# A change to a kernel

A Trainium2 kernel in raw Bass. Each change is traced through the code before it is run; then its result is given, and at the end why.

## The inputs

From the reference program:

~~~python
kernel_name = 'mk_conv_preact_d4_conv_nchw16_29c659'
~~~

The reference program's inputs, by name, type and shape:

~~~text
x: float32 [1, 16, 2048, 2048]
L0_conv_weights: float32 [15, 16, 16]
L0_conv_bias: float32 [15]
L1_conv_weights: float32 [15, 16, 16]
L1_conv_bias: float32 [15]
L2_conv_weights: float32 [15, 16, 16]
L2_conv_bias: float32 [15]
L3_conv_weights: float32 [15, 16, 16]
L3_conv_bias: float32 [15]
~~~

## The kernel

This version passes the check below. Parts that the changes do not touch are left out, as marked.

~~~python
from contextlib import ExitStack
import numpy as np
import concourse.bass as bass
from concourse import mybir
LAYERS = 4
CH = 16
BLK = 128
PAIR = 2 * CH
SUB = 4
RANGE = 64
WROWS = 2
WIDE = PAIR * WROWS
COLS = BLK // WIDE
CHUNKS = RANGE // WROWS
REGIONS = CHUNKS // COLS
BANK_REGIONS = 4
SUMS = 20
TWO = 2 * WIDE + 1
VW = CHUNKS // 2 * TWO
ROWS = 6 * CH
FEATS = 5 * CH
EPS = 1e-5
V_SLOTS = 4
U_, V_, E_, B_, P_, Q_ = (slice(CH * k, CH * k + CH) for k in range(6))
(D_DIA, D_GAM, D_TRACE, D_RHO, D_TOTAL, R_DIA, SWAP, R_GAM, SAME, S_DIA, S_GAM, ALL_TRACE, R_RHO, S_RHO,
 ALL_TOTAL) = range(15)
def pair_tiles(n):
    return [(r, J) for r in range(n // RANGE) for J in range(r * RANGE // BLK, n // BLK)]
def strips(n):
    groups = n // SUB
    out = [[(0, 0, 0, n)]]
    for q in range(1, groups // 2):
        out.append([(0, q, SUB * q, n - SUB * q), (n - SUB * q, groups - q, n - SUB * q, SUB * q)])
    return out + [[(0, groups // 2, n // 2, n // 2)]]
def lay_out(x):
    n = x.shape[2]
    x = x[0]
    xt = np.ascontiguousarray(x.transpose(0, 2, 1))
    tiles = pair_tiles(n)
    v = np.zeros((len(tiles), BLK, CHUNKS // 2, TWO), np.float32)
    v[:, :, :, WIDE] = 1.0
    row, col = np.arange(RANGE)[:, None], np.arange(BLK)[None]
    for t, (r, J) in enumerate(tiles):
        rows, cols = slice(r * RANGE, (r + 1) * RANGE), slice(J * BLK, (J + 1) * BLK)
        for h, a in enumerate((x, xt)):
            blk = a[:, rows, cols]
            if r * RANGE // BLK == J:
                i, j = row + r * RANGE, col + J * BLK
                blk = np.where((i <= j if h == 0 else i < j)[None], blk, np.float32(0))
            blk = blk.reshape(CH, CHUNKS // 2, 2, WROWS, BLK).transpose(4, 1, 2, 0, 3)
            for k in range(2):
                at = k * (WIDE + 1) + h * CH * WROWS
                v[t, :, :, at:at + CH * WROWS] = blk[:, :, k].reshape(BLK, CHUNKS // 2, CH * WROWS)
    z = np.zeros((len(strips(n)), 2, CH, SUB, n), np.float32)
    for q, strip in enumerate(strips(n)):
        for at, g, j, width in strip:
# ... lines 57 to 59 left out
def as_units(z):
    count, _, n = z.shape
    twos = z[:count - 1].reshape(count // 2, 2, BLK, n).transpose(0, 2, 1, 3)
    return np.ascontiguousarray(twos).reshape(count // 2, BLK, 2 * n), np.ascontiguousarray(z[count - 1, :, 0:n // 2])
# ... lines 64 to 72 left out
        for at, g, j, width in strip:
# ... lines 74 to 79 left out
def constants(n):
    eye = np.eye
    part = np.arange(BLK)
    half, chan_of, sub_of = part // (CH * SUB), part // SUB % CH, part % SUB
    v_half, v_chan = part % WIDE // (CH * WROWS), part // WROWS % CH
    v_sub = part // WIDE * WROWS + part % WROWS
    sign = np.where(half == 0, 1., -1.)
    v_sign = np.where(v_half == 0, 1., -1.)
    r, o = np.arange(ROWS)[:, None], np.arange(ROWS)[None]
# ... lines 89 to 92 left out
    own_chan = (chan_of[:, None] == np.arange(CH)).astype(np.float64)
    def gram_place(first, weight):
        m = np.zeros((BLK, FEATS))
        m[:, first:first + CH] = (v_chan[:, None] == np.arange(CH)) * weight[:, None] / (2. * n * n)
        return m
    def channel_spread(first, weight):
        m = np.zeros((FEATS, BLK))
        m[first:first + CH] = own_chan.T * weight / 2
        return m
# ... lines 102 to 126 left out
    where, at = {}, 0
# ... lines 128 to 133 left out
def build(nc, n, v, twos, half, dia, dia_pair, weights, biases, const_f32, twos_out, half_out, out_dia, where):
    F32 = mybir.dt.float32
    ALU, ACT, AX = mybir.AluOpType, mybir.ActivationFunctionType, mybir.AxisListType
    nb = n // BLK
    nr = n // RANGE
    groups = n // SUB
    per_block = BLK // SUB
    tiles = pair_tiles(n)
    last_of_range = {r: t for t, (r, J) in enumerate(tiles)}
    todo = strips(n)
    half_strip = len(todo) - 1
    units = [(2 * d, 2 * d + 1) for d in range(half_strip // 2)]
    units.insert(4, (half_strip,))
    order = [(u, k, q) for u, unit in enumerate(units) for k, q in enumerate(unit)]
    BANK = min(512, n)
# ... lines 149 to 151 left out
    with ctx:
        def sb(name, shape, dt=F32):
            return ctx.enter_context(nc.sbuf_tensor(name, shape, dt))
        def sem(name):
            return ctx.enter_context(nc.semaphore(name))
        Z_OWN = 17
        early = sb("early", [BLK, V_SLOTS * VW])
        ring_own = sb("ring_own", [BLK, Z_OWN, n])
        vbuf = early[:, :].rearrange("p (s w) -> p s w", s=V_SLOTS)
# ... lines 161 to 163 left out
        after = min(V_SLOTS * VW // n, 8) // 2
        reuse = after - 1
        TWOS = own_twos + after
# ... lines 167 to 169 left out
        def home(u):
            if units[u] == (half_strip,):
                return half_buf, TWOS, 0
            d = units[u][0] // 2
            return two_buf[d % TWOS], d % TWOS, d // TWOS
        def strip_buf(u, k):
            return home(u)[0] if units[u] == (half_strip,) else home(u)[0][:, k * n:(k + 1) * n]
        const = sb("const", [BLK, const_f32.shape[1]])
        col_sum = sb("col_sum", [BLK, nb, PAIR])
        part_sum = sb("part_sum", [BLK, SUMS, PAIR])
        row_sum = sb("row_sum", [BLK, groups])
        row_term = row_sum
        stage_buf = sb("stage", [BLK, max(2 * REGIONS * WIDE, n, nb * FEATS + SUB * BLK)])
        stage = stage_buf[:, 0:2 * REGIONS * WIDE].rearrange("p (s m w) -> p s m w", s=2, m=REGIONS)
        f1s = stage_buf[:, 0:nb * FEATS].rearrange("p (b f) -> p b f", f=FEATS)
        coef_s = stage_buf[0:FEATS, nb * FEATS:nb * FEATS + SUB * BLK].rearrange("f (a m) -> f a m", a=SUB)
        col_term = stage_buf[:, 0:n]
        gram_all = sb("gram_all", [BLK, REGIONS, max(WIDE, 48)])
# ... lines 188 to 193 left out
        bias_sb = sb("bias_sb", [1, LAYERS, 15])
        beta = sb("beta", [1, LAYERS])
        step_m = sb("step_m", [97, LAYERS, ROWS])
        step_mean = sb("step_mean", [97, LAYERS, ROWS])
# ... lines 198 to 215 left out
        wsize = LAYERS * 6 * ROWS
        place_size = 2 * wsize + 4 * LAYERS * CH
        early_size = place_size + LAYERS * 15 * CH + 2 * nb * FEATS + LAYERS * ROWS
        early_slots = -(-early_size // n)
        early_use = ring_own[:, Z_OWN - early_slots:, :].rearrange("p s w -> p (s w)")
        place_buf = early_use[0:CH, 0:place_size]
        at = place_size + LAYERS * 15 * CH
        wt = early_use[0:CH, place_size:at].rearrange("p (l k o) -> p l k o", l=LAYERS, k=15)
        dia2 = early_use[:, at:at + nb * FEATS].rearrange("p (b f) -> p b f", f=FEATS)
        dia2s = early_use[:, at + nb * FEATS:at + 2 * nb * FEATS].rearrange("p (b f) -> p b f", f=FEATS)
        brow = early_use[0:1, at + 2 * nb * FEATS:early_size].rearrange("p (l r) -> p l r", l=LAYERS)
        place = [place_buf[:, m * wsize:(m + 1) * wsize].rearrange("p (l r o) -> p l r o", l=LAYERS, r=6)
                 for m in range(2)]
        wtmp = place_buf[:, 2 * wsize:place_size].rearrange("p (k l o) -> p k l o", k=4, l=LAYERS)
        ps = ctx.enter_context(nc.psum_tensor("ps", [BLK, 8, 512], F32))
        def regions(r):
            half = ps[:, r % 2 * 4:r % 2 * 4 + 4, 0:BANK_REGIONS * (WIDE + 2)]
            return half.rearrange("p b (m w) -> p b m w", m=BANK_REGIONS)
        dia_acc = ps[0:FEATS, 0, 512 - FEATS:512]
        def c(name):
            rows, at, width = where[name]
            return const[0:rows, at:at + width]
        ident, sub = c("ident"), c("sub")
        def by_channel(s):
            slot = vbuf[:, s]
            return bass.AP(slot.tensor, slot.offset, [list(slot.ap[0]), [WROWS, PAIR], [TWO, CHUNKS // 2],
                                                      [WIDE + 1, 2], [1, WROWS]])
        v_in = [sem(f"v_in{s}") for s in range(V_SLOTS)]
        z_in = [sem(f"z_in{s}") for s in range(TWOS + 1)]
        z_out = [sem(f"z_out{s}") for s in range(TWOS + 1)]
        const_in, dia_loaded, weights_in = sem("const_in"), sem("dia_loaded"), sem("weights_in")
        dia_scaled, dia_multiplied, dia_cov_done = sem("dia_scaled"), sem("dia_multiplied"), sem("dia_cov_done")
        gram_done, summed, sum_added = sem("gram_done"), sem("summed"), sem("sum_added")
        gram_staged, sums_taken, gram_added = sem("gram_staged"), sem("sums_taken"), sem("gram_added")
        place_done, matrices_in, beta_done = sem("place_done"), sem("matrices_in"), sem("beta_done")
        pool_own, dve_own = sem("pool_own"), sem("dve_own")
        to_pe, from_pe = sem("to_pe"), sem("from_pe")
# ... lines 253 to 258 left out
        def _(sp):
            def load(u):
                buf, s, _ = home(u)
                sp.dma_start(buf, half if s == TWOS else twos[units[u][0] // 2]).then_inc(z_in[s], 16)
            for t in range(len(tiles)):
                if t >= V_SLOTS:
                    sp.wait_ge(gram_done, t - V_SLOTS + 1)
                    sp.wait_ge(summed, t - V_SLOTS + 1)
                sp.dma_start(vbuf[:, t % V_SLOTS], v[t]).then_inc(v_in[t % V_SLOTS], 16)
                if t == V_SLOTS - 1:
                    for layer in range(LAYERS):
                        sp.dma_start(wt[:, layer], weights[layer].rearrange("k c o -> c k o")).then_inc(weights_in, 16)
                        sp.dma_start(bias_sb[:, layer],
                                     biases[layer].rearrange("(z k) -> z k", z=1)).then_inc(weights_in, 16)
                    sp.dma_start(const[:, :], const_f32).then_inc(const_in, 16)
                    sp.dma_start(dia2[:, :, :], dia_pair).then_inc(dia_loaded, 16)
                    sp.dma_start(dia_in[:, :, :], dia).then_inc(dia_loaded, 16)
                if t == len(tiles) // 2:
                    sp.wait_ge(place_done, 1)
                    for m, dst in enumerate((step_m, step_mean)):
                        for rb in range(6):
                            sp.dma_start(dst[rb * CH:(rb + 1) * CH], place[m][:, :, rb, :]).then_inc(matrices_in, 16)
                    sp.wait_ge(beta_done, 1)
                    sp.dma_start(step_mean[96:97], brow[:, :, :]).then_inc(matrices_in, 16)
            sp.wait_ge(matrices_in, 16 * 13)
            sp.wait_ge(dia_cov_done, 1)
            for u in range(own_twos + 1):
                load(u)
            sp.wait_ge(gram_done, len(tiles))
            sp.wait_ge(summed, len(tiles))
            for u in range(own_twos + 1, len(units)):
                _, s, turn = home(u)
                if turn == 0 and s >= own_twos + reuse:
                    sp.wait_ge(col_term_done, 1)
                    sp.wait_ge(row_term_done, 1)
                    sp.wait_ge(dia_ready, 1)
                if turn:
                    sp.wait_ge(z_out[s], 16 * turn)
                load(u)
            for s in range(TWOS):
                sp.wait_ge(z_out[s], 16 * len(range(s, half_strip // 2, TWOS)))
            sp.wait_ge(z_out[TWOS], 16)
            sp.wait_ge(dia_out, 16 * 4)
        @block.gpsimd
        def _(pool):
            own = [0]
            def link(ins):
                own[0] += 1
                ins.then_inc(pool_own, 1)
                pool.wait_ge(pool_own, own[0])
            def add_gram(r):
                pool.wait_ge(gram_staged, r + 1)
                if r:
                    pool.wait_ge(gram_added, r)
                nc.gpsimd.tensor_tensor(gram_all[:, :, 0:WIDE], gram_all[:, :, 0:WIDE], stage[:, r % 2],
                                        ALU.add).then_inc(gram_added, 1)
            link(nc.gpsimd.memset(gram_all[:, :, :], 0.0))
            link(nc.gpsimd.memset(col_sum[:, :, :], 0.0))
            pool.wait_ge(weights_in, 16 * 2 * LAYERS)
            coefs, mean_coefs = place
            def w(k):
                return wt[:, :, k, :]
            def put(dst, a, b, op=ALU.add):
                link(nc.gpsimd.tensor_tensor(dst, a, b, op))
            def neg(dst, a):
                link(nc.gpsimd.tensor_scalar(dst, a, -1.0, None, ALU.mult))
            link(nc.gpsimd.memset(coefs, 0.0))
            link(nc.gpsimd.memset(mean_coefs, 0.0))
            UR, VR, ER, BR, PR, QR = range(6)
# ... lines 328 to 355 left out
            mb = mean_coefs
            def more(rb, cols, a, op=ALU.add):
                put(mb[:, :, rb, cols], mb[:, :, rb, cols], a, op)
            for rb, r, s_ in ((UR, R_RHO, S_RHO), (VR, R_GAM, S_GAM), (ER, R_DIA, S_DIA)):
# ... lines 360 to 374 left out
            own[0] += 1
            nc.gpsimd.tensor_tensor(mb[:, :, BR, E_], mb[:, :, BR, E_], td, ALU.subtract).then_inc(pool_own, 1)
            pool.wait_ge(pool_own, own[0])
            nc.gpsimd.memset(col[:, 7:8], 0.0).then_inc(place_done, 1)
            for t, (r, J) in enumerate(tiles):
                pool.wait_ge(summed, t + 1)
                if t:
                    pool.wait_ge(sum_added, t)
                nc.gpsimd.tensor_tensor(col_sum[:, J], col_sum[:, J], part_sum[:, t % SUMS], ALU.add).then_inc(sum_added, 1)
                if last_of_range[r] == t and r:
                    add_gram(r - 1)
            add_gram(nr - 1)
        @block.scalar
        def _(act):
            for r in range(nr):
                act.wait_ge(gram_done, last_of_range[r] + 1)
                if r >= 2:
                    act.wait_ge(gram_added, r - 1)
                nc.scalar.activation(stage[:, r % 2].rearrange("p (b m) w -> p b m w", m=BANK_REGIONS),
                                     regions(r)[:, :, :, 1:1 + WIDE], ACT.Copy).then_inc(gram_staged, 1)
                for k in range(COLS):
                    lanes = slice(k * WIDE, (k + 1) * WIDE)
                    at = 0 if k % 2 else WIDE + 1
                    last = nc.scalar.activation(
                        row_sum[lanes, r * REGIONS:(r + 1) * REGIONS].rearrange("p (b m) -> p b m", m=BANK_REGIONS),
                        regions(r)[lanes, :, :, at], ACT.Copy)
                last.then_inc(sums_taken, 1)
                if r == 1:
                    act.wait_ge(dia_multiplied, 1)
                    nc.scalar.activation(dia_cov[:, :], dia_acc, ACT.Copy).then_inc(dia_cov_done, 1)
            def root(layer):
                act.wait_ge(root_in, layer + 1)
                nc.scalar.activation(col[:, 4:5], col[:, 3:4], ACT.Sqrt).then_inc(root_out, 1)
            root(0)
            act.wait_ge(f2_ready, 1)
            for b in range(banks):
                last = nc.scalar.activation(f2[:, b * BANK:(b + 1) * BANK], ps[0:FEATS, 4 + b, 0:BANK], ACT.Copy)
            last.then_inc(f2_done, 1)
            for layer in range(1, LAYERS):
                root(layer)
            act.wait_ge(terms_ready, 2)
            nc.scalar.activation(col_term[:, :].rearrange("p (b w) -> p b w", b=banks),
                                 ps[:, 4:4 + banks, 0:BANK], ACT.Copy).then_inc(col_term_done, 1)
            for p, (u, k, q) in enumerate(order):
                buf, s, _ = home(u)
                if k == len(units[u]) - 1:
                    act.wait_ge(finished, p + 1)
                    act.dma_start(half_out if s == TWOS else twos_out[units[u][0] // 2], buf).then_inc(z_out[s], 16)
                if q == half_strip:
                    act.wait_ge(dia_taken, 1)
                    for m in range(4):
                        act.dma_start(out_dia[m], dia_sb[32 * m:32 * m + CH, :]).then_inc(dia_out, 16)
        @block.vector
        def _(dve):
            own = [0]
            def link(ins):
                own[0] += 1
                ins.then_inc(dve_own, 1)
                dve.wait_ge(dve_own, own[0])
            tt = nc.vector.tensor_tensor
            for t in range(len(tiles)):
                s = t % V_SLOTS
                dve.wait_ge(v_in[s], 16 * (t // V_SLOTS + 1))
                if t >= SUMS:
                    dve.wait_ge(sum_added, t - SUMS + 1)
                nc.vector.tensor_reduce(part_sum[:, t % SUMS], by_channel(s), AX.XYZ, ALU.add).then_inc(summed, 1)
                if t == 4:
                    dve.wait_ge(const_in, 16)
                    dve.wait_ge(dia_loaded, 32)
                    tt(dia2s[:, :, :], dia2[:, :, :], c("dia_scale").unsqueeze(1).to_broadcast([BLK, nb, FEATS]),
                       ALU.mult).then_inc(dia_scaled, 1)
                if t == 8:
                    dve.wait_ge(weights_in, 16 * 2 * LAYERS)
                    link(nc.vector.tensor_reduce(beta[:, :], bias_sb[:, :, :], AX.X, ALU.add))
                    link(nc.vector.memset(brow[:, :, :], 0.0))
                    nc.vector.tensor_copy(brow[:, :, 0:4 * CH],
                                          beta[:, :].unsqueeze(2).to_broadcast([1, LAYERS, 4 * CH])).then_inc(beta_done, 1)
                    link(nc.vector.memset(rs[:, :, :], 0.0))
                    link(nc.vector.memset(normed[:, :], 0.0))
                    nc.vector.memset(normed[96:97, FEATS:FEATS + 1], 1.0)
                    nc.vector.memset(m80[:, :, :], 0.0)
                    link(nc.vector.memset(mean_row[:, :], 0.0))
            dve.wait_ge(sum_added, len(tiles))
            dve.wait_ge(gram_done, len(tiles))
            dve.wait_ge(sums_taken, nr)
            dve.wait_ge(matrices_in, 16 * 13)
            tt(spread, row_sum[:, :].unsqueeze(2).to_broadcast([BLK, groups, SUB]),
               c("v_sub").unsqueeze(1).to_broadcast([BLK, groups, SUB]), ALU.mult).then_inc(to_pe, 1)
            nc.vector.tensor_copy(f1[:, :, 2 * CH:3 * CH], dia_in[:, :, :])
            dve.wait_ge(gram_added, nr)
            link(nc.vector.tensor_reduce(gram[:, :], gram_all[:, :, 0:WIDE].rearrange("p m w -> p w m"), AX.X, ALU.add))
            g3 = gram[:, :].rearrange("p (c a) -> p c a", a=WROWS)
            nc.vector.memset(ones, 1.0)
# ... lines 468 to 471 left out
            tt(rs[:, 1, 4 * CH:], gram_own[:, 0:CH], gram_own[:, CH:], ALU.subtract)
            dve.wait_ge(from_pe, 1)
            by_row = ps[:, 0, 0:nb * PAIR].rearrange("p (b c) -> p b c", c=PAIR)
            tt(f1[:, :, 0:CH], col_sum[:, :, CH:], by_row[:, :, 0:CH], ALU.add)
            link(tt(f1[:, :, CH:2 * CH], col_sum[:, :, 0:CH], by_row[:, :, CH:], ALU.add))
            nc.vector.tensor_scalar(f1[:, :, 0:2 * CH], f1[:, :, 0:2 * CH], 1.0 / n, None, ALU.mult).then_inc(to_pe, 1)
            dve.wait_ge(to_pe, 2)
            dve.wait_ge(from_pe, 2)
            link(nc.vector.tensor_copy(means[:, :], ps[:, 2, 0:3 * CH]))
            for k in range(2):
# ... lines 482 to 493 left out
            link(nc.vector.tensor_copy(state_t[:, :], c("state_t")))
            dve.wait_ge(from_pe, 3)
            link(nc.vector.tensor_copy(state[:, FEATS:], ps[0:ROWS, 0, 0:1]))
            link(nc.vector.tensor_copy(m_col[:, :], ps[0:FEATS, 0, 1:2]))
            dve.wait_ge(dia_cov_done, 1)
            link(tt(phi[:, :], ps[0:FEATS, 3, 0:FEATS], dia_cov[:, :], ALU.add))
            tt(phi[:, :], phi[:, :], c("blocks"), ALU.mult).then_inc(to_pe, 1)
            pe_in, pe_out = 4, 3
            for layer in range(LAYERS):
                dve.wait_ge(from_pe, pe_out + 1)
                link(tt(col[:, 0:1], state[:, FEATS:], ps[0:ROWS, 0, 0:1], ALU.subtract))
                link(tt(col[:, 1:2], col[:, 0:1], col[:, 0:1], ALU.mult))
                link(tt(prod[:, :], state[:, 0:FEATS], ps[0:ROWS, 1, 0:FEATS], ALU.mult))
                nc.vector.tensor_reduce(col[:, 2:3], prod[:, :], AX.X, ALU.add).then_inc(to_pe, 1)
                dve.wait_ge(from_pe, pe_out + 2)
                nc.vector.tensor_scalar(col[:, 3:4], ps[0:ROWS, 2, 0:1], EPS, None, ALU.add).then_inc(root_in, 1)
                dve.wait_ge(root_out, layer + 1)
                link(nc.vector.reciprocal(col[:, 5:6], col[:, 4:5]))
                link(tt(col[:, 2:3], col[:, 5:6], col[:, 5:6], ALU.mult))
# ... lines 513 to 516 left out
                tt(normed[0:ROWS, FEATS:], col[:, 0:1], col[:, 5:6], ALU.mult).then_inc(to_pe, 1)
                dve.wait_ge(from_pe, pe_out + 3)
                tt(state[:, :], state[:, :], ps[0:ROWS, 3, 0:FEATS + 1], ALU.add)
                tt(mean_row[:, :], mean_row[:, :], ps[0:1, 2, 256:256 + ROWS], ALU.add)
                tt(state_t[:, :], state_t[:, :], ps[0:FEATS, 0, 256:256 + ROWS], ALU.add).then_inc(to_pe, 1)
                pe_in, pe_out = pe_in + 3, pe_out + 3
            dve.wait_ge(to_pe, pe_in)
            tt(coef[:, 2], state_t[:, V_], state_t[:, P_], ALU.subtract)
            link(tt(coef[:, 3], state_t[:, U_], state_t[:, P_], ALU.subtract))
# ... lines 526 to 528 left out
            for h in range(2):
                nc.vector.tensor_copy(by_half[:, h], coef[:, h].unsqueeze(2).to_broadcast([FEATS, CH, SUB]))
                for a in range(SUB):
                    tt(coef_s[:, a].rearrange("f (h c a) -> f h c a", h=2, a=SUB)[:, h],
                       coef[:, 1 - h].unsqueeze(2).to_broadcast([FEATS, CH, SUB]),
                       c("own_sub")[0:FEATS, a * SUB:(a + 1) * SUB].unsqueeze(1).to_broadcast([FEATS, CH, SUB]), ALU.mult)
            dve.wait_ge(from_pe, pe_out + 1)
            link(tt(krow[:, :], mean_row[:, U_], ps[0:1, 2, 0:CH], ALU.subtract))
            nc.vector.tensor_copy(k_col[:, 0], krow[:, :].unsqueeze(2).to_broadcast([1, CH, SUB]))
            nc.vector.tensor_copy(k_row[:, 1], krow[:, :].unsqueeze(2).to_broadcast([1, CH, SUB]))
            tt(mixer[:, :, :], ps[:, 0, 0:PAIR].unsqueeze(2).to_broadcast([BLK, PAIR, SUB]),
               sub.unsqueeze(1).to_broadcast([BLK, PAIR, SUB]), ALU.mult).then_inc(to_pe, 1)
            dve.wait_ge(terms_ready, 1)
            nc.vector.tensor_copy(row_term[:, :], ps[:, 3, 0:groups]).then_inc(row_term_done, 1)
            dve.wait_ge(row_term_done, 1)
            dve.wait_ge(col_term_done, 1)
            for p, (u, k, q) in enumerate(order):
                buf, first = strip_buf(u, k), 4 * (p % 2)
                acc = ps[:, first:first + banks, 0:BANK]
                dve.wait_ge(mixed, p + 1)
                for at, g, j, width in todo[q]:
                    done = 0
# ... lines 551 to 568 left out
                if q == half_strip:
                    dve.wait_ge(dia_ready, 1)
                    for m in range(4):
                        last = nc.vector.tensor_copy(dia_sb[32 * m:32 * m + CH, :],
                                                     ps[32 * m:32 * m + CH, first + 3, 0:quarter])
                    last.then_inc(dia_taken, 1)
        @block.tensor
        def _(pe):
            mm = nc.tensor.matmul
            for t, (r, J) in enumerate(tiles):
                s = t % V_SLOTS
                opens = t == 0 or tiles[t - 1][0] != r
                closes = last_of_range[r] == t
                if opens and r >= 2:
                    pe.wait_ge(gram_staged, r - 1)
                    pe.wait_ge(sums_taken, r - 1)
                if opens and r == 2:
                    pe.wait_ge(dia_scaled, 1)
                    for b in range(nb):
                        last = mm(dia_acc, dia2s[:, b], dia2[:, b], start=b == 0, stop=b == nb - 1)
                    last.then_inc(dia_multiplied, 1)
                    pe.wait_ge(dia_cov_done, 1)
                pe.wait_ge(v_in[s], 16 * (t // V_SLOTS + 1))
                for k in range(CHUNKS):
                    m, lane, odd = k // COLS, k % COLS * WIDE, k % 2
                    at = k // 2 * TWO + odd * (WIDE + 1)
                    last = mm(regions(r)[lane:lane + WIDE, m // BANK_REGIONS, m % BANK_REGIONS, 1 - odd:WIDE + 2 - odd],
                              vbuf[:, s, at:at + WIDE], vbuf[:, s, at - odd:at - odd + WIDE + 1],
                              start=opens and m % BANK_REGIONS == 0, stop=closes and m % BANK_REGIONS == BANK_REGIONS - 1)
                last.then_inc(gram_done, 1)
            one = ones[:, 0:1]
            pe.wait_ge(sums_taken, nr)
            pe.wait_ge(to_pe, 1)
            for b in range(nb):
                last = mm(ps[:, 0, b * PAIR:(b + 1) * PAIR],
                          spread[:, b * per_block:(b + 1) * per_block].rearrange("p g a -> p (g a)"),
                          c("pair"), start=True, stop=True)
            last.then_inc(from_pe, 1)
            pe.wait_ge(to_pe, 2)
            for b in range(nb):
                last = mm(ps[:, 2, 0:3 * CH], c("mean"), f1[:, b, 0:3 * CH], start=b == 0, stop=b == nb - 1)
            last.then_inc(from_pe, 1)
            pe.wait_ge(to_pe, 3)
            mm(ps[0:ROWS, 0, 0:1], mean_row[:, :], one, start=True, stop=True)
            mm(ps[0:FEATS, 0, 1:2], m80[:, 0], one, start=True, stop=True)
# ... lines 614 to 619 left out
            for b in range(nb):
                last = nc.tensor.transpose(ps[0:FEATS, 4 + b * BLK // BANK, b * BLK % BANK:b * BLK % BANK + BLK],
                                           f1[:, b], ident)
            last.then_inc(f2_ready, 1)
            pe_in = 4
            for layer in range(LAYERS):
                pe.wait_ge(to_pe, pe_in)
                mm(ps[0:ROWS, 0, 0:1], c("centre"), state[:, FEATS:], start=True, stop=True)
                mm(ps[0:ROWS, 1, 0:FEATS], state_t[:, :], phi[:, :], start=True, stop=True).then_inc(from_pe, 1)
                pe.wait_ge(to_pe, pe_in + 1)
                mm(ps[0:ROWS, 2, 0:1], c("energy"), col[:, 2:3], start=True, stop=False)
                mm(ps[0:ROWS, 2, 0:1], c("energy_mean"), col[:, 1:2], start=False, stop=True).then_inc(from_pe, 1)
                pe.wait_ge(to_pe, pe_in + 2)
                mm(ps[0:ROWS, 3, 0:FEATS], step_m[0:ROWS, layer], normed[0:ROWS, 0:FEATS], start=True, stop=True)
                mm(ps[0:ROWS, 3, FEATS:FEATS + 1], step_mean[:, layer], normed[:, FEATS:], start=True, stop=True)
# ... lines 635 to 637 left out
                pe_in += 3
            pe.wait_ge(to_pe, pe_in)
            mm(ps[:, 0, 0:CH], c("spread_p"), state_t[:, P_], start=True, stop=False)
            mm(ps[:, 0, 0:CH], c("spread_q"), state_t[:, Q_], start=False, stop=True)
            mm(ps[:, 0, CH:PAIR], c("spread_p"), state_t[:, P_], start=True, stop=False)
            mm(ps[:, 0, CH:PAIR], c("spread_nq"), state_t[:, Q_], start=False, stop=True)
            mm(ps[0:1, 2, 0:CH], m_col[:, :], state_t[:, P_], start=True, stop=True).then_inc(from_pe, 1)
            pe.wait_ge(to_pe, pe_in + 1)
            pe.wait_ge(f2_done, 1)
            by_sub = f2.rearrange("f (g a) -> f g a", a=SUB)
            for a in range(SUB):
# ... lines 649 to 651 left out
            for b in range(banks):
                mm(ps[:, 4 + b, 0:BANK], coef_t[:, :, :].rearrange("f c a -> f (c a)"), f2[:, b * BANK:(b + 1) * BANK],
                   start=True, stop=False)
                last = mm(ps[:, 4 + b, 0:BANK], k_col[:, :, :, :].rearrange("z h c a -> z (h c a)"), ones[:, 0:BANK],
                          start=False, stop=True)
            last.then_inc(terms_ready, 1)
            for p, (u, k, q) in enumerate(order):
                buf, first = strip_buf(u, k), 4 * (p % 2)
                _, s, turn = home(u)
                width = sum(s_[3] for s_ in todo[q])
                if p == 0:
                    pe.wait_ge(row_term_done, 1)
                elif p == 1:
                    pe.wait_ge(col_term_done, 1)
                else:
                    pe.wait_ge(finished, p - 1)
# ... lines 668 to 681 left out
def kernel(x, **inputs):
# ... lines 683 to 686 left out
    def dram(name, a):
        arrays[name] = a
        aps[name] = nc.dram_tensor(name, a.shape, mybir.dt.from_np(a.dtype), kind="ExternalInput").ap()
        return aps[name]
    x = np.asarray(x)
    n = x.shape[2]
    nb = n // BLK
# ... lines 694 to 701 left out
    half = dram("half_in", half_in)
# ... lines 703 to 707 left out
    twos_out = nc.dram_tensor("out", twos_in.shape, mybir.dt.float32, kind="ExternalOutput").ap()
    half_out = nc.dram_tensor("half_out", half_in.shape, mybir.dt.float32, kind="ExternalOutput").ap()
    out_dia = nc.dram_tensor("out_dia", (4, CH, n // 4), mybir.dt.float32, kind="ExternalOutput").ap()
# ... lines 711 to 714 left out
~~~

## The check

Each version is built for the chip and then run in the instruction-level simulator with its race detector on. The run must end, and the outputs must be finite and agree with the reference within bounds. A version can fail by a data race, a semaphore race, a deadlock, NaN or inf, wrong values, a read of memory that it has not written, or a refusal by the build. The simulator fills memory that was never written with NaN and refuses most reads of bytes that still belong to an earlier tile.

## Change 1, to the kernel above

~~~diff
--- before.py
+++ after.py
@@ -14,18 +14,29 @@
 CHUNKS = RANGE // WROWS
 REGIONS = CHUNKS // COLS
 BANK_REGIONS = 4
-SUMS = 20
-TWO = 2 * WIDE + 1
-VW = CHUNKS // 2 * TWO
+SUMS = 32
+MARKS = 2
+FOUR = PAIR * SUB + MARKS * COLS
+VW = RANGE // SUB * FOUR
+QUAD = 4
+V_SLOTS = 2 * QUAD
 ROWS = 6 * CH
 FEATS = 5 * CH
 EPS = 1e-5
-V_SLOTS = 4
 U_, V_, E_, B_, P_, Q_ = (slice(CH * k, CH * k + CH) for k in range(6))
 (D_DIA, D_GAM, D_TRACE, D_RHO, D_TOTAL, R_DIA, SWAP, R_GAM, SAME, S_DIA, S_GAM, ALL_TRACE, R_RHO, S_RHO,
  ALL_TOTAL) = range(15)
 def pair_tiles(n):
-    return [(r, J) for r in range(n // RANGE) for J in range(r * RANGE // BLK, n // BLK)]
+    nb = n // BLK
+    out = []
+    for J in range(nb // 2 + 1):
+        for e in range(2):
+            for first in (J, nb - J) if 0 < J < nb // 2 else (J,):
+                out += [(2 * first + e, k) for k in range(first, nb)]
+    return out
+def quads(n):
+    tiles = pair_tiles(n)
+    return [list(dict.fromkeys(r for r, _ in tiles[t:t + QUAD])) for t in range(0, len(tiles), QUAD)]
 def strips(n):
     groups = n // SUB
     out = [[(0, 0, 0, n)]]
@@ -37,20 +48,19 @@
     x = x[0]
     xt = np.ascontiguousarray(x.transpose(0, 2, 1))
     tiles = pair_tiles(n)
-    v = np.zeros((len(tiles), BLK, CHUNKS // 2, TWO), np.float32)
-    v[:, :, :, WIDE] = 1.0
+    v = np.zeros((len(tiles), BLK, RANGE // SUB, FOUR), np.float32)
     row, col = np.arange(RANGE)[:, None], np.arange(BLK)[None]
     for t, (r, J) in enumerate(tiles):
+        at = PAIR * SUB + COLS * quads(n)[t // QUAD].index(r)
+        v[t, :, :, at:at + COLS] = 1.0
         rows, cols = slice(r * RANGE, (r + 1) * RANGE), slice(J * BLK, (J + 1) * BLK)
         for h, a in enumerate((x, xt)):
             blk = a[:, rows, cols]
             if r * RANGE // BLK == J:
                 i, j = row + r * RANGE, col + J * BLK
                 blk = np.where((i <= j if h == 0 else i < j)[None], blk, np.float32(0))
-            blk = blk.reshape(CH, CHUNKS // 2, 2, WROWS, BLK).transpose(4, 1, 2, 0, 3)
-            for k in range(2):
-                at = k * (WIDE + 1) + h * CH * WROWS
-                v[t, :, :, at:at + CH * WROWS] = blk[:, :, k].reshape(BLK, CHUNKS // 2, CH * WROWS)
+            blk = blk.reshape(CH, RANGE // SUB, SUB, BLK).transpose(3, 1, 0, 2)
+            v[t, :, :, h * CH * SUB:(h + 1) * CH * SUB] = blk.reshape(BLK, RANGE // SUB, CH * SUB)
     z = np.zeros((len(strips(n)), 2, CH, SUB, n), np.float32)
     for q, strip in enumerate(strips(n)):
         for at, g, j, width in strip:
@@ -82,7 +92,7 @@
     part = np.arange(BLK)
     half, chan_of, sub_of = part // (CH * SUB), part // SUB % CH, part % SUB
     v_half, v_chan = part % WIDE // (CH * WROWS), part // WROWS % CH
-    v_sub = part // WIDE * WROWS + part % WROWS
+    v_sub = part % WROWS * COLS + part // WIDE
     sign = np.where(half == 0, 1., -1.)
     v_sign = np.where(v_half == 0, 1., -1.)
     r, o = np.arange(ROWS)[:, None], np.arange(ROWS)[None]
@@ -139,7 +149,7 @@
     groups = n // SUB
     per_block = BLK // SUB
     tiles = pair_tiles(n)
-    last_of_range = {r: t for t, (r, J) in enumerate(tiles)}
+    spans = quads(n)
     todo = strips(n)
     half_strip = len(todo) - 1
     units = [(2 * d, 2 * d + 1) for d in range(half_strip // 2)]
@@ -154,7 +164,7 @@
             return ctx.enter_context(nc.sbuf_tensor(name, shape, dt))
         def sem(name):
             return ctx.enter_context(nc.semaphore(name))
-        Z_OWN = 17
+        Z_OWN = 13
         early = sb("early", [BLK, V_SLOTS * VW])
         ring_own = sb("ring_own", [BLK, Z_OWN, n])
         vbuf = early[:, :].rearrange("p (s w) -> p s w", s=V_SLOTS)
@@ -176,11 +186,10 @@
             return home(u)[0] if units[u] == (half_strip,) else home(u)[0][:, k * n:(k + 1) * n]
         const = sb("const", [BLK, const_f32.shape[1]])
         col_sum = sb("col_sum", [BLK, nb, PAIR])
-        part_sum = sb("part_sum", [BLK, SUMS, PAIR])
         row_sum = sb("row_sum", [BLK, groups])
         row_term = row_sum
-        stage_buf = sb("stage", [BLK, max(2 * REGIONS * WIDE, n, nb * FEATS + SUB * BLK)])
-        stage = stage_buf[:, 0:2 * REGIONS * WIDE].rearrange("p (s m w) -> p s m w", s=2, m=REGIONS)
+        stage_buf = sb("stage", [BLK, max(2 * REGIONS * (WIDE + MARKS), n, nb * FEATS + SUB * BLK)])
+        stage = stage_buf[:, 0:2 * REGIONS * (WIDE + MARKS)].rearrange("p (s m w) -> p s m w", s=2, m=REGIONS)
         f1s = stage_buf[:, 0:nb * FEATS].rearrange("p (b f) -> p b f", f=FEATS)
         coef_s = stage_buf[0:FEATS, nb * FEATS:nb * FEATS + SUB * BLK].rearrange("f (a m) -> f a m", a=SUB)
         col_term = stage_buf[:, 0:n]
@@ -216,8 +225,9 @@
         wsize = LAYERS * 6 * ROWS
         place_size = 2 * wsize + 4 * LAYERS * CH
         early_size = place_size + LAYERS * 15 * CH + 2 * nb * FEATS + LAYERS * ROWS
-        early_slots = -(-early_size // n)
+        early_slots = -(-(early_size + SUMS * PAIR) // n)
         early_use = ring_own[:, Z_OWN - early_slots:, :].rearrange("p s w -> p (s w)")
+        part_sum = ring_own[:, Z_OWN - 1, n // 2:n // 2 + SUMS * PAIR].rearrange("p (s c) -> p s c", c=PAIR)
         place_buf = early_use[0:CH, 0:place_size]
         at = place_size + LAYERS * 15 * CH
         wt = early_use[0:CH, place_size:at].rearrange("p (l k o) -> p l k o", l=LAYERS, k=15)
@@ -228,25 +238,24 @@
                  for m in range(2)]
         wtmp = place_buf[:, 2 * wsize:place_size].rearrange("p (k l o) -> p k l o", k=4, l=LAYERS)
         ps = ctx.enter_context(nc.psum_tensor("ps", [BLK, 8, 512], F32))
-        def regions(r):
-            half = ps[:, r % 2 * 4:r % 2 * 4 + 4, 0:BANK_REGIONS * (WIDE + 2)]
+        def regions(q):
+            half = ps[:, q % 2 * 4:q % 2 * 4 + 4, 0:BANK_REGIONS * (WIDE + MARKS)]
             return half.rearrange("p b (m w) -> p b m w", m=BANK_REGIONS)
         dia_acc = ps[0:FEATS, 0, 512 - FEATS:512]
         def c(name):
             rows, at, width = where[name]
             return const[0:rows, at:at + width]
         ident, sub = c("ident"), c("sub")
-        def by_channel(s):
-            slot = vbuf[:, s]
-            return bass.AP(slot.tensor, slot.offset, [list(slot.ap[0]), [WROWS, PAIR], [TWO, CHUNKS // 2],
-                                                      [WIDE + 1, 2], [1, WROWS]])
+        def chunk(s, k, width):
+            rows = vbuf[:, s].rearrange("p (q e b) -> p q e b", q=RANGE // SUB, b=COLS)
+            return rows[:, k // COLS, 0:width, k % COLS]
         v_in = [sem(f"v_in{s}") for s in range(V_SLOTS)]
         z_in = [sem(f"z_in{s}") for s in range(TWOS + 1)]
         z_out = [sem(f"z_out{s}") for s in range(TWOS + 1)]
         const_in, dia_loaded, weights_in = sem("const_in"), sem("dia_loaded"), sem("weights_in")
         dia_scaled, dia_multiplied, dia_cov_done = sem("dia_scaled"), sem("dia_multiplied"), sem("dia_cov_done")
         gram_done, summed, sum_added = sem("gram_done"), sem("summed"), sem("sum_added")
-        gram_staged, sums_taken, gram_added = sem("gram_staged"), sem("sums_taken"), sem("gram_added")
+        gram_staged, gram_added = sem("gram_staged"), sem("gram_added")
         place_done, matrices_in, beta_done = sem("place_done"), sem("matrices_in"), sem("beta_done")
         pool_own, dve_own = sem("pool_own"), sem("dve_own")
         to_pe, from_pe = sem("to_pe"), sem("from_pe")
@@ -260,26 +269,18 @@
             def load(u):
                 buf, s, _ = home(u)
                 sp.dma_start(buf, half if s == TWOS else twos[units[u][0] // 2]).then_inc(z_in[s], 16)
+            for layer in range(LAYERS):
+                sp.dma_start(wt[:, layer], weights[layer].rearrange("k c o -> c k o")).then_inc(weights_in, 16)
+                sp.dma_start(bias_sb[:, layer], biases[layer].rearrange("(z k) -> z k", z=1)).then_inc(weights_in, 16)
             for t in range(len(tiles)):
                 if t >= V_SLOTS:
                     sp.wait_ge(gram_done, t - V_SLOTS + 1)
                     sp.wait_ge(summed, t - V_SLOTS + 1)
                 sp.dma_start(vbuf[:, t % V_SLOTS], v[t]).then_inc(v_in[t % V_SLOTS], 16)
                 if t == V_SLOTS - 1:
-                    for layer in range(LAYERS):
-                        sp.dma_start(wt[:, layer], weights[layer].rearrange("k c o -> c k o")).then_inc(weights_in, 16)
-                        sp.dma_start(bias_sb[:, layer],
-                                     biases[layer].rearrange("(z k) -> z k", z=1)).then_inc(weights_in, 16)
                     sp.dma_start(const[:, :], const_f32).then_inc(const_in, 16)
                     sp.dma_start(dia2[:, :, :], dia_pair).then_inc(dia_loaded, 16)
                     sp.dma_start(dia_in[:, :, :], dia).then_inc(dia_loaded, 16)
-                if t == len(tiles) // 2:
-                    sp.wait_ge(place_done, 1)
-                    for m, dst in enumerate((step_m, step_mean)):
-                        for rb in range(6):
-                            sp.dma_start(dst[rb * CH:(rb + 1) * CH], place[m][:, :, rb, :]).then_inc(matrices_in, 16)
-                    sp.wait_ge(beta_done, 1)
-                    sp.dma_start(step_mean[96:97], brow[:, :, :]).then_inc(matrices_in, 16)
             sp.wait_ge(matrices_in, 16 * 13)
             sp.wait_ge(dia_cov_done, 1)
             for u in range(own_twos + 1):
@@ -306,14 +307,19 @@
                 own[0] += 1
                 ins.then_inc(pool_own, 1)
                 pool.wait_ge(pool_own, own[0])
-            def add_gram(r):
-                pool.wait_ge(gram_staged, r + 1)
-                if r:
-                    pool.wait_ge(gram_added, r)
-                nc.gpsimd.tensor_tensor(gram_all[:, :, 0:WIDE], gram_all[:, :, 0:WIDE], stage[:, r % 2],
-                                        ALU.add).then_inc(gram_added, 1)
+            def add_quad(q):
+                got = stage[:, q % 2]
+                pool.wait_ge(gram_staged, q + 1)
+                if q:
+                    pool.wait_ge(gram_added, q)
+                nc.gpsimd.tensor_tensor(gram_all[:, :, 0:WIDE], gram_all[:, :, 0:WIDE], got[:, :, 0:WIDE], ALU.add)
+                for k, r in enumerate(spans[q]):
+                    rows = row_sum[:, r * REGIONS:(r + 1) * REGIONS]
+                    last = nc.gpsimd.tensor_tensor(rows, rows, got[:, :, WIDE + k], ALU.add)
+                last.then_inc(gram_added, 1)
             link(nc.gpsimd.memset(gram_all[:, :, :], 0.0))
             link(nc.gpsimd.memset(col_sum[:, :, :], 0.0))
+            link(nc.gpsimd.memset(row_sum[:, :], 0.0))
             pool.wait_ge(weights_in, 16 * 2 * LAYERS)
             coefs, mean_coefs = place
             def w(k):
@@ -381,27 +387,29 @@
                 if t:
                     pool.wait_ge(sum_added, t)
                 nc.gpsimd.tensor_tensor(col_sum[:, J], col_sum[:, J], part_sum[:, t % SUMS], ALU.add).then_inc(sum_added, 1)
-                if last_of_range[r] == t and r:
-                    add_gram(r - 1)
-            add_gram(nr - 1)
+                if t % QUAD == QUAD - 1 and t > QUAD:
+                    add_quad(t // QUAD - 1)
+            add_quad(len(spans) - 1)
         @block.scalar
         def _(act):
-            for r in range(nr):
-                act.wait_ge(gram_done, last_of_range[r] + 1)
-                if r >= 2:
-                    act.wait_ge(gram_added, r - 1)
-                nc.scalar.activation(stage[:, r % 2].rearrange("p (b m) w -> p b m w", m=BANK_REGIONS),
-                                     regions(r)[:, :, :, 1:1 + WIDE], ACT.Copy).then_inc(gram_staged, 1)
-                for k in range(COLS):
-                    lanes = slice(k * WIDE, (k + 1) * WIDE)
-                    at = 0 if k % 2 else WIDE + 1
-                    last = nc.scalar.activation(
-                        row_sum[lanes, r * REGIONS:(r + 1) * REGIONS].rearrange("p (b m) -> p b m", m=BANK_REGIONS),
-                        regions(r)[lanes, :, :, at], ACT.Copy)
-                last.then_inc(sums_taken, 1)
-                if r == 1:
+            for q in range(len(spans)):
+                act.wait_ge(gram_done, QUAD * (q + 1))
+                if q >= 2:
+                    act.wait_ge(gram_added, q - 1)
+                nc.scalar.activation(stage[:, q % 2].rearrange("p (b m) w -> p b m w", m=BANK_REGIONS),
+                                     regions(q), ACT.Copy).then_inc(gram_staged, 1)
+                if q == 1:
                     act.wait_ge(dia_multiplied, 1)
                     nc.scalar.activation(dia_cov[:, :], dia_acc, ACT.Copy).then_inc(dia_cov_done, 1)
+                if q == 5:
+                    act.wait_ge(place_done, 1)
+                if 5 <= q < 17:
+                    m, rb = divmod(q - 5, 6)
+                    dst = (step_m, step_mean)[m]
+                    act.dma_start(dst[rb * CH:(rb + 1) * CH], place[m][:, :, rb, :]).then_inc(matrices_in, 16)
+                if q == 17:
+                    act.wait_ge(beta_done, 1)
+                    act.dma_start(step_mean[96:97], brow[:, :, :]).then_inc(matrices_in, 16)
             def root(layer):
                 act.wait_ge(root_in, layer + 1)
                 nc.scalar.activation(col[:, 4:5], col[:, 3:4], ACT.Sqrt).then_inc(root_out, 1)
@@ -437,7 +445,10 @@
                 dve.wait_ge(v_in[s], 16 * (t // V_SLOTS + 1))
                 if t >= SUMS:
                     dve.wait_ge(sum_added, t - SUMS + 1)
-                nc.vector.tensor_reduce(part_sum[:, t % SUMS], by_channel(s), AX.XYZ, ALU.add).then_inc(summed, 1)
+                nc.vector.tensor_reduce(
+                    part_sum[:, t % SUMS],
+                    vbuf[:, s].rearrange("p (q w) -> p q w", w=FOUR)[:, :, 0:PAIR * SUB].rearrange(
+                        "p q (c a) -> p c q a", a=SUB), AX.XY, ALU.add).then_inc(summed, 1)
                 if t == 4:
                     dve.wait_ge(const_in, 16)
                     dve.wait_ge(dia_loaded, 32)
@@ -456,12 +467,11 @@
                     link(nc.vector.memset(mean_row[:, :], 0.0))
             dve.wait_ge(sum_added, len(tiles))
             dve.wait_ge(gram_done, len(tiles))
-            dve.wait_ge(sums_taken, nr)
+            dve.wait_ge(gram_added, len(spans))
             dve.wait_ge(matrices_in, 16 * 13)
             tt(spread, row_sum[:, :].unsqueeze(2).to_broadcast([BLK, groups, SUB]),
                c("v_sub").unsqueeze(1).to_broadcast([BLK, groups, SUB]), ALU.mult).then_inc(to_pe, 1)
             nc.vector.tensor_copy(f1[:, :, 2 * CH:3 * CH], dia_in[:, :, :])
-            dve.wait_ge(gram_added, nr)
             link(nc.vector.tensor_reduce(gram[:, :], gram_all[:, :, 0:WIDE].rearrange("p m w -> p w m"), AX.X, ALU.add))
             g3 = gram[:, :].rearrange("p (c a) -> p c a", a=WROWS)
             nc.vector.memset(ones, 1.0)
@@ -575,29 +585,31 @@
         @block.tensor
         def _(pe):
             mm = nc.tensor.matmul
-            for t, (r, J) in enumerate(tiles):
-                s = t % V_SLOTS
-                opens = t == 0 or tiles[t - 1][0] != r
-                closes = last_of_range[r] == t
-                if opens and r >= 2:
-                    pe.wait_ge(gram_staged, r - 1)
-                    pe.wait_ge(sums_taken, r - 1)
-                if opens and r == 2:
-                    pe.wait_ge(dia_scaled, 1)
-                    for b in range(nb):
-                        last = mm(dia_acc, dia2s[:, b], dia2[:, b], start=b == 0, stop=b == nb - 1)
-                    last.then_inc(dia_multiplied, 1)
-                    pe.wait_ge(dia_cov_done, 1)
-                pe.wait_ge(v_in[s], 16 * (t // V_SLOTS + 1))
-                for k in range(CHUNKS):
-                    m, lane, odd = k // COLS, k % COLS * WIDE, k % 2
-                    at = k // 2 * TWO + odd * (WIDE + 1)
-                    last = mm(regions(r)[lane:lane + WIDE, m // BANK_REGIONS, m % BANK_REGIONS, 1 - odd:WIDE + 2 - odd],
-                              vbuf[:, s, at:at + WIDE], vbuf[:, s, at - odd:at - odd + WIDE + 1],
-                              start=opens and m % BANK_REGIONS == 0, stop=closes and m % BANK_REGIONS == BANK_REGIONS - 1)
-                last.then_inc(gram_done, 1)
+            def quad(parity, turn):
+                for slot in range(QUAD * parity, QUAD * parity + QUAD):
+                    opens, closes = slot % QUAD == 0, slot % QUAD == QUAD - 1
+                    pe.wait_ge(v_in[slot], 16 * (turn + 1))
+                    for k in range(CHUNKS):
+                        m, lane = k // COLS, k % COLS * WIDE
+                        last = mm(regions(parity)[lane:lane + WIDE, m // BANK_REGIONS, m % BANK_REGIONS],
+                                  chunk(slot, k, WIDE), chunk(slot, k, WIDE + MARKS),
+                                  start=opens and m % BANK_REGIONS == 0,
+                                  stop=closes and m % BANK_REGIONS == BANK_REGIONS - 1)
+                    last.then_inc(gram_done, 1)
+            quad(0, 0)
+            quad(1, 0)
+            pe.wait_ge(gram_staged, 1)
+            pe.wait_ge(dia_scaled, 1)
+            for b in range(nb):
+                last = mm(dia_acc, dia2s[:, b], dia2[:, b], start=b == 0, stop=b == nb - 1)
+            last.then_inc(dia_multiplied, 1)
+            with pe.Fori(1, len(spans) // 2) as turn:
+                pe.wait_ge(gram_staged, 2 * turn - 1)
+                quad(0, turn)
+                pe.wait_ge(gram_staged, 2 * turn)
+                quad(1, turn)
             one = ones[:, 0:1]
-            pe.wait_ge(sums_taken, nr)
+            pe.wait_ge(gram_staged, len(spans))
             pe.wait_ge(to_pe, 1)
             for b in range(nb):
                 last = mm(ps[:, 0, b * PAIR:(b + 1) * PAIR],
~~~

### Trace

1. Hunks in order.
 - Constants: SUMS 32, MARKS 2, FOUR = 32·4 + 2·2 = 132, VW = 16·132 = 2112, QUAD 4, V_SLOTS 8. `pair_tiles` is reordered and `quads` is new.
 - `lay_out`: v rows of 132 with mark columns.
 - `constants`: `v_sub` formula.
 - `build`: `spans`, Z_OWN 13, `part_sum` moved into `ring_own`, wider `stage`, `early_slots`, `regions(q)` at 66 columns per region, and `chunk` in place of `by_channel`. `sums_taken` is removed.
 - SP: weight loads come first, and the matrix DMAs leave this queue.
 - Pool: `add_quad`, `row_sum` memset, and adds into `row_sum`.
 - ACT: one staging copy per quad, the dia copy at q == 1, and matrix DMAs at q = 5..17.
 - DVE: new reduce view, and a `gram_added` wait replaces `sums_taken`.
 - PE: `quad(parity, turn)`, dia matmuls after two quads, a `Fori` loop, and the `dia_cov_done` wait removed.

2. Size of n. `acc = ps[:, first:first + banks, 0:BANK]` with first 0 or 4 gives banks ≤ 4. The dia result sits in bank `first + 3`, with `quarter` columns. `q == 17` needs at least 18 quads. `part_sum` ends at n//2 + 1024, which must be ≤ n, so n ≥ 2048. Bank limits give n ≤ 2048. So n = 2048, nb = 16, 272 tiles and 68 quads.

3. Can a quad hold three ranges, while there are only two marks? For J = 0 a range has 16 tiles. For J = 1 the runs are 15 and 1, for J = 3 they are 13 and 3, and for J = 7 they are 9 and 7. Each pair sums to 16, a multiple of 4, and J = 8 gives 8 and 8. Each quad has at most two ranges. `first` covers 0..15 once each, so no tile is lost.

4. Chunk layout. `vbuf[:, s]` of 2112 splits as q=16, e=66, b=2. Channel c, row a sits at 4c + a, so e = 2c + a//2 and b = a%2. Marks at 128 + 2·idx give e = 64 + idx for both b. Lane is b·64, so the sub row is (part%2)·2 + part//64. This equals `part % WROWS * COLS + part // WIDE`. The values agree. The mark columns of a 66-wide moving operand give row sums in columns 64 and 65, and `got[:, :, WIDE + k]` reads exactly these for `spans[q][k]`.

5. Reduce on DVE. The view `p c q a` is [128, 32, 16, 4] over columns 0:128 only, and AX.XY leaves 32 values. Marks are excluded.

6. Does `part_sum` overlap early data? wsize = 2304 and place_size = 4864. early_size = 4864 + 960 + 2560 + 384 = 8768. early_slots = ceil(9792/2048) = 5, so `early_use` begins at slot 8. `part_sum` begins at 4·2048 + 1024 = 9216 in that view and ends at 10240. 8768 < 9216, so they are disjoint. The `half_buf` and `own_twos` lines are left out. The `half` DMA has n//2 columns, which suits the first half of slot 12.

7. Space. `early` grows by 34560 bytes, `ring_own` shrinks by 32768, `part_sum` gives back 2560 and `stage` adds 256. The net is −512 bytes, so no refusal from space.

8. v slots. The DMA for tile t+8 waits `gram_done` ≥ t+1 and `summed` ≥ t+1, so both readers of the slot are finished. PE waits 16·(turn+1) on `v_in[slot]`: turn 1 needs 32 and turn 33 needs 544, matching 34 loads per slot.

9. Staging. ACT at q waits `gram_done` 4(q+1), and from q = 2 `gram_added` ≥ q−1, which frees stage slot q%2. Pool runs `add_quad(0)` at t = 7, `add_quad(66)` at t = 271, then `add_quad(67)`. The `gram_added` increment is on the last add. Each Q7 core takes its instructions one after another, and each add stays on its own partitions. The next quad waits `gram_added` before touching `gram_all` or a repeated `row_sum` range. The memset of `row_sum` is linked.

10. Deadlock. ACT q = 1 needs `dia_multiplied`. PE needs `dia_scaled`, which DVE gives at t == 4 after const and dia DMAs issued after tile 7, which no semaphore gates. ACT q = 5 waits `place_done`, which needs only weights. DVE runs to t = 31 before needing `sum_added`. Matrix DMAs: q = 5..16 gives 12 and q = 17 gives 1, total 13, as `16 * 13` asks. No cycle is found.

11. PSUM reuse by quads. In turn 1, quad(0) is q = 2 and must follow staging of q = 0: `gram_staged` ≥ 1. In turn 33, quad(0) is q = 66, q = 64 must be staged, and 65 = 2·33 − 1. quad(1) needs 66. The staged copies themselves are ordered.

12. Start flags. k = 0 and k = 1 in each bank's first region start lanes 0–63 and 64–127, two separate quadrant pairs. Later regions overwrite where bits are clear. Each bank uses columns 0:264, while `dia_acc` uses bank 0, columns 432:512, partitions 0–79. The dia matmuls wait `gram_staged` 1, so q = 0 has been read out.

13. What orders the ACT read of `dia_acc` against PE's next writes to bank 0? ACT at q == 1 does `act.wait_ge(dia_multiplied, 1)` and then `nc.scalar.activation(dia_cov[:, :], dia_acc, ACT.Copy)`. PE increments `dia_multiplied` on the last dia matmul and enters `Fori` at turn 1. Its first wait is `gram_staged` ≥ 2·1 − 1 = 1, already met before the dia matmuls. Its second is `v_in[0]` ≥ 32, for tile 8, whose load waits only `gram_done` ≥ 1 and `summed` ≥ 1. Then `quad(0, 1)` writes `regions(0)`, starting with bank 0, lanes 0–63, columns 0:66. The removed `pe.wait_ge(dia_cov_done, 1)` was the line that held PE back. The next wait, `gram_staged` ≥ 2, is before quad(1) and does not cover the dia copy either, since that copy follows staging of q = 1 on ACT. Only turn 2, with `gram_staged` ≥ 3, implies the copy is issued.

14. Is it harmless because columns differ? The bytes do not overlap, so the `dia_acc` data is not overwritten. The Trainium skill's PSUM page says a TensorE write and a ScalarE read on the same bank and 32-partition quadrant at once raise a collision even at disjoint columns, and asks for guarding by bank × quadrant. Partitions 0–63 are quadrants 0 and 1, and the ACT read covers 0–79. The conflict is real.

15. Likelihood of overlap. ACT starts its copy on `dia_multiplied`, the same event after which PE goes on. Tile 8 can be loaded long before, as DVE passes tile 0 before stalling at t == 4 on const. The two accesses start nearly together.

16. Remaining places. Final DVE reads wait `gram_added` 68, covering all `row_sum` adds. PE's `by_row` write to bank 0 waits `gram_staged` 68. `f1s` and `col_term` reuse `stage` after every add.

17. Weighing. Layout, counts and slots close. The one open place is bank 0 between the `dia_acc` copy on ScalarE and the first matmuls of turn 1 on TensorE, with no semaphore between them. The forecast is a reported PSUM bank conflict. The remaining chance of a pass lies in a detector that compares only bytes.

Verdict before the run: it fails with a data race (chance of passing: 20 in 100).

### Result

The version failed with a data race.

~~~text
PsumBankConflict: PSUM bank conflict (core 0): Activation READ(ps) and the earlier PE WRITE(ps) both use PSUM bank 0, partitions 0-31, and nothing orders them: the earlier instruction is PE instruction #279 and engine Activation is only synchronized with PE instructions through #272.
Prior Instruction I-5304 :  PE Matmult out=[dt.float32@ps_set+198:[[4096, 64], [1, 66]]] in=[dt.float32@early_set+396:[[16896, 128], [2, 66]], dt.float32@early_set+396:[[16896, 128], [2, 64]]] start_tensor_calc=False stop_tensor_calc=False tile_size=(128, 64) tile_position=(0, 0) 
Current Instruction I-2364 : ACT Activation wait:S[dia_multiplied]>=1 out=[dt.float32@dia_cov_set:[[80, 80], [1, 80]]] in=[dt.float32@ps_set+432:[[4096, 80], [1, 80]], 0, 1, 0] func=ActivationFunctionType.Copy  update:S[dia_cov_done]++1
~~~

## Trying a fix

Step 13 found this fault. PE #279 writes `ps_set+198`, region 3 of bank 0 for tile 8 in slot 0, while ACT's `dia_acc` copy is ordered only through #272, the last dia matmul. A repair can hold PE until `dia_cov_done` before the `Fori` loop.

~~~diff
--- before.py
+++ after.py
@@ -604,4 +604,5 @@
                 last = mm(dia_acc, dia2s[:, b], dia2[:, b], start=b == 0, stop=b == nb - 1)
             last.then_inc(dia_multiplied, 1)
+            pe.wait_ge(dia_cov_done, 1)
             with pe.Fori(1, len(spans) // 2) as turn:
                 pe.wait_ge(gram_staged, 2 * turn - 1)
~~~

The restored wait puts every bank 0 write of turn 1 after the ScalarE copy. It closes no cycle: ACT reaches that copy after `gram_done` 8 and `dia_multiplied`, both given before the wait. No memory or count changes. The remaining risk is a fault later in the run, in the register-based waits, the moved `part_sum` or left-out lines, that the early stop hid; the recounted layout and counts make a pass likely. Chance of passing: 85 in 100.

The patched version passed the check.

The run confirms that with PE held until `dia_cov_done` the conflict is gone and that no second fault shows in the simulator; the patched version was not run on a chip. The patch cures the fault and keeps the quads, the marks and the loop. ScalarE makes the `dia_acc` copy after it stages q = 1, so the wait holds the matmuls of turn 1 until both are done. That also orders `quad(0, 1)` after the staging of q = 1, which reads banks 4 to 7 and did not conflict with its writes to banks 0 to 3. The place before the loop is one choice: the rule asks only that the copy be complete before the next TensorE write to bank 0 in a quadrant that the copy reads. The printed lines show no other place to mend.

## Why change 1 failed

The Trainium skill's PSUM page decides the case: a TensorE write and a ScalarE read in one bank and quadrant at once collide, even at disjoint columns. Before the change, `pe.wait_ge(dia_cov_done, 1)` after the dia matmuls kept PE off the bank until the copy was complete. A chip would be exposed too: an overlap raises `PSUM_COLLISION` and the reader mostly gets wrong data; how often the two would overlap there is not run.

The trace in hindsight. The forecast of the data race was right. Step 13 decided it, by asking what orders the `dia_acc` copy against turn 1, and step 14 supplied the bank and quadrant rule. Step 2 took n = 2048 partly from `banks`, whose definition is left out, and step 6 left `half_buf` and `own_twos` open; the patched version passed with both as they were. The result settles the doubt in step 17: the detector compares banks and partitions, not only bytes. Step 15's claim that the accesses start nearly together is an estimate that the message does not measure.

To carry over. When a rewrite drops a wait, list each PSUM access by another engine that it ordered, reads and writes alike, and check bank and 32-partition quadrant rather than columns against the next accesses of the engine that waited.
